# A change to a kernel

A Trainium2 kernel in Tile for eight cores. Each change is traced through the code before it is run; then its result is given, and at the end why.

## The inputs

From the reference program:

~~~python
kernel_name = 'mk_cond_seq_d1_seqx_r4_31f89e'
~~~

The reference program's inputs, by name, type and shape, before any split over the cores:

~~~text
x: bfloat16 [8, 512, 256]
cond_2048: bfloat16 [8, 512]
mask_BxSx1_fk1: bfloat16 [8, 512, 1]
L0_cond_ln_w: bfloat16 [256]
L0_cond_ln_b: bfloat16 [256]
L0_cond_Wq: bfloat16 [256, 256]
L0_cond_bq: bfloat16 [256]
L0_cond_Wk: bfloat16 [256, 256]
L0_cond_bk: bfloat16 [256]
L0_cond_Wv: bfloat16 [256, 256]
L0_cond_bv: bfloat16 [256]
L0_cond_W_emb: bfloat16 [512, 512]
L0_cond_b_emb: bfloat16 [512]
L0_cond_ln2_w: bfloat16 [256]
L0_cond_ln2_b: bfloat16 [256]
L0_cond_W_out: bfloat16 [256, 256]
L0_cond_b_out: bfloat16 [256]
~~~

## The kernel

This version passes the check below.

~~~python
from concourse import mybir, bass
from concourse.replica_groups import get_cc_xor_peer_info
BF = mybir.dt.bfloat16
F32 = mybir.dt.float32
I32 = mybir.dt.int32
ALU = mybir.AluOpType
ACTF = mybir.ActivationFunctionType
AX = mybir.AxisListType
ENG = mybir.EngineType
EPS = 1e-5
def input_shard_spec():
    b = ("core_a", "core_b", "hbm")
    return {
        "x": (b, None, None),
        "cond_2048": (b, None),
        "mask_BxSx1_fk1": (b, None, None),
    }
def accumulate(nc, items, start=True, stop=True, reopen=False):
    for i, (o, l, r) in enumerate(items):
        nc.tensor.matmul(o, l, r, start=start and i == 0, stop=stop and i == len(items) - 1, skip_group_check=reopen)
ORDER = """
st_.V.0 st_.V.1 ag.V.0 ag.V.1 st_.V.3 mcp.P st_.V.2 pw.G.0 kmask.P.0 mc_.A ag.V.3 ag.V.2 kmask.P.1 xn_.V.1
pw.G.1 xn_.V.0 xT.P.1 xn_.V.3 vcp.P xT.P.0 xn_.V.2 vb.P.1 vc_.A xev.V.0.1 xev.A.0.0 xT.P.3 xT.P.2 vb.P.0
xev.A.1.0 xev.V.1.1 qb.P.0 vmm.P.0 ce_.A kmm.P.0.0 kmm.P.0.1 vmm.P.1 kmax.V.0 kmm.P.1.0 vev.A.1 kmm.P.1.1
qmm.P.0 G_.G.0 kmax.V.1 qb.P.1 kexp.A.0 qmm.P.1 vmm.P.2 cr_.V vev.V.0 vmm.P.3 kexp.A.1 G_.G.1 ktr.P.0 qred.V.1
qmm.P.2 vev.A.3 qred.V.0 ktr.P.1 vev.A.2 qmm.P.3 ekev.V.0 qsub.P.0 ekev.A.1 qsub.P.1 qred.V.2 vcp2.P attmm.P.0
qexp.A.1 qred.V.3 attmm.P.1 qexp.A.0 vc2_.V qtr.P.1 arec.V.0 qsub.P.3 vc2p.G arec.V.1 ep.P aev.V.0 eqev.A.1
aev.V.1 qexp.A.3 qtr.P.0 em_.V ymm.P.1 eqev.A.0 qtr.P.3 dA_.V.0 dA_.G.1 qsub.P.2 yrec.V.1 Bt.G eqev.A.3 ymm.P.0
ymul.V.1 abc.P Bb_.G qexp.A.2 opre.P.3 yrec.V.0 dB_.G.0 abcev.A ysq.V.1 dB_.G.1 qtr.P.2 load.A opre.P.0 ymean.V.1
ymul.V.0 bpre.P.1 pwy.G.1 ymm.P.3 z_.V.1 bpre.P.0 d.G.1 opre.P.1 ysq.V.0 yTr.P.1 yrec.V.3 ymean.V.0 sil.A.1
ymul.V.3 pwy.G.0 eqev.A.2 z_.V.0 om.P.1 d.G.0 ymm.P.2 ysq.V.3 oev.A.1 yTr.P.0 bpre.P.3 yrec.V.2 opre.P.2
ymean.V.3 sil.A.0 ymul.V.2 pwy.G.3 z_.V.3 om.P.0 d.G.3 bpre.P.2 ysq.V.2 oev.A.0 yTr.P.3 ymean.V.2 sil.A.3 z_.V.2
pwy.G.2 om.P.3 d.V.2 oev.A.3 yTr.P.2 sil.A.2 om.P.2 oev.A.2
"""
def kernel(tc, ins, outs):
    nc = tc.nc
    out = outs[0]
    P = "L0_cond_"
    x = ins["x"]
    V, A, T, G, S = nc.vector, nc.scalar, nc.tensor, nc.gpsimd, nc.sync
    with tc.sbuf_pool(name="sb", bufs=1) as sb, tc.tile_pool(
        name="ps", bufs=1, space=bass.MemoryType.PSUM
    ) as ps:
        def tile(shape, dt, name):
            return sb.tile(shape, dt, name=name)
        tiles = {}
        def bank(name, b, shape, dt=F32):
            if name not in tiles:
                tiles[name] = ps.tile(shape, dt, tag=f"b{b}", name=name)
            return tiles[name]
        recv = [tile([128, 8, 256], BF, f"recv{t}") for t in range(4)]
        ot = [tile([128, 256], BF, f"ot{t}") for t in range(4)]
        with tc.manual_schedule(engines={ENG.PE, ENG.DVE, ENG.Activation, ENG.SP, ENG.Pool}):
            xs = [tile([128, 256], BF, "x0"), tile([128, 256], BF, "x1"), tile([128, 2, 256], BF, "x23")]
            xv = x[0].rearrange("(t p) d -> p t d", p=128)
            S.dma_start(out=xs[0][:], in_=xv[:, 0])
            S.dma_start(out=xs[1][:], in_=xv[:, 1])
            S.dma_start(out=xs[2][:], in_=xv[:, 2:4])
            X = [xs[0][:], xs[1][:], xs[2][:, 0], xs[2][:, 1]]
            vr = tile([8, 128], BF, "vr")
            vr2 = tile([8, 128], BF, "vr2")
            def rows(t, r0, name, n, eng):
                src = ins[name] if name.startswith(P) else ins[name][0]
                eng.dma_start(out=t[r0 : r0 + n, :], in_=src.rearrange("(c p) -> c p", p=128))
            def wload(name, n=2, w=256):
                t = tile([128, n, w], BF, name)
                S.dma_start(out=t[:], in_=ins[P + name].rearrange("(c p) d -> p c d", p=128))
                return t
            def bload(name):
                t = tile([128, 256], BF, name + "_b")
                S.dma_start(out=t[:], in_=ins[P + name].rearrange("(o d) -> o d", o=1).broadcast_to([128, 256]))
                return t
            wz = tile([128, 256], BF, "wz")
            mb = tile([128, 512], BF, "mb")
            V.memset(wz[:], 0.0)
            V.memset(mb[32:64, :], 1.0)
            V.memset(mb[64:128, :], 1.0)
            S.dma_start(out=mb[0:32, :], in_=ins["mask_BxSx1_fk1"][0].rearrange("t o -> o t").broadcast_to([32, 512]))
            Wk = wload("Wk")
            bvb = bload("bv")
            bqb = bload("bq")
            Wv = wload("Wv")
            Wq = wload("Wq")
            We = wload("W_emb", 4, 512)
            Wo = wload("W_out")
            bob = bload("b_out")
            pid = S.partition_id()
            A.preload_act_table_set("exp_and_others")
            rows(vr, 0, P + "ln_w", 2, G)
            rows(vr, 2, P + "ln_b", 2, G)
            rows(vr, 4, "cond_2048", 4, G)
            ident = tile([128, 128], BF, "ident")
            G.memset(ident[:], 0.0)
            G.affine_select(out=ident[:], in_=ident[:], compare_op=ALU.not_equal, fill=1.0,
                            base=0, pattern=[[-1, 128]], channel_multiplier=1)
            row0 = tile([128, 128], BF, "row0")
            V.memset(row0[:], 0.0)
            V.memset(row0[0:1, :], 1.0)
            mrow = tile([128, 128], BF, "mrow")
            V.memset(mrow[:], 0.0)
            V.memset(mrow[0:1, :], 1.0e6)
            V.memset(mrow[32:33, :], -1.0e6)
            mhalf = tile([128, 2], F32, "mhalf")
            V.memset(mhalf[:], -0.5)
            ones = tile([128, 128], BF, "ones")
            V.memset(ones[:], 1.0)
            vs = tile([128, 4, 2, 130], BF, "vs")
            V.memset(vs[:, :, :, 128:130], 1.0)
            bmask = tile([128, 128], BF, "bmask")
            att = [tile([128, 132], BF, f"att{c}") for c in range(2)]
            def late_consts():
                rows(vr2, 0, P + "b_emb", 4, G)
                rows(vr2, 4, P + "ln2_w", 2, G)
                rows(vr2, 6, P + "ln2_b", 2, G)
                G.memset(bmask[:], 0.0)
                for h in range(4):
                    G.memset(bmask[32 * h : 32 * h + 32, 32 * h : 32 * h + 32], 1.0)
                for c in range(2):
                    G.memset(att[c][:, 128:132], 0.0)
                    for h in range(4):
                        G.memset(att[c][32 * h : 32 * h + 32, 128 + h : 129 + h], 1.0)
            wp = bank("wp", 6, [128, 256])
            for i in range(14):
                T.matmul(wp[:], wz[:, 0:128], wz[:], start=True, stop=True)
            mc = tile([128, 4], F32, "mc")
            st = [tile([128, 6], F32, f"st{t}") for t in range(4)]
            mv = [tile([128, 2, 2], F32, f"mv{h}") for h in range(2)]
            rs = [tile([128, 2], F32, f"rs{h}") for h in range(2)]
            xn = [tile([128, 256], BF, f"xn{t}") for t in range(4)]
            vc = tile([128, 8], F32, "vc")
            xnT = [[tile([128, 256], BF, f"xnT{h}{c}") for c in range(2)] for h in range(2)]
            ce = tile([128, 4], F32, "ce")
            cr = tile([128, 4], F32, "cr")
            cs = tile([128, 4], BF, "cs")
            em = tile([128, 4], F32, "em")
            Bb = tile([128, 2], F32, "Bb")
            dA = [tile([128, 128], BF, f"dA{c}") for c in range(2)]
            dB = [tile([128, 128], BF, f"dB{c}") for c in range(2)]
            Abc = tile([128, 256], BF, "Abc")
            vc2 = tile([128, 8], F32, "vc2")
            nk = [tile([128, 1], F32, f"nk{c}") for c in range(2)]
            rk = [tile([128, 1], F32, f"rk{c}") for c in range(2)]
            ekT = [tile([128, 512], BF, f"ekT{c}") for c in range(2)]
            ek = [tile([128, 4, 128], BF, f"ek{c}") for c in range(2)]
            mq = [tile([128, 8], BF, f"mq{t}") for t in range(4)]
            eqn = [tile([128, 256], BF, f"eqn{t}") for t in range(4)]
            eqT = [tile([128, 2, 128], BF, f"eqT{t}") for t in range(4)]
            rq = [tile([128, 2, 4], F32, f"rq{t}") for t in range(4)]
            y = [tile([128, 2, 4, 32], BF, f"y{t}") for t in range(4)]
            sty = [tile([128, 6], F32, f"sty{t}") for t in range(4)]
            mvy = [tile([128, 2], F32, f"mvy{t}") for t in range(4)]
            r2 = [tile([128, 1], F32, f"r2{t}") for t in range(4)]
            z = [tile([128, 256], BF, f"z{t}") for t in range(4)]
            dg = [tile([128, 128], BF, f"dg{t}") for t in range(4)]
            hT = [tile([128, 2, 128], BF, f"hT{t}") for t in range(4)]
            def kT(c):
                return bank(f"kT{c}", c, [128, 512])
            def xp(h, c):
                return bank(f"xp{h}{c}", 2 + h if c else 6 + h, [128, 256], BF)
            def vp(h):
                return bank(f"vp{h}", 4 + h, [128, 2, 256])
            def qp(h):
                return bank(f"qp{h}", 2 + h, [128, 2, 256])
            def ekp(c):
                return bank(f"ekp{c}", 6 + c, [128, 4, 128], BF)
            def eqp(t):
                return bank(f"eqp{t}", 4 + t % 2, [128, 2, 128], BF)
            def ap(c):
                return bank(f"ap{c}", c, [128, 129])
            def yp(t):
                return bank(f"yp{t}", t % 2, [128, 2, 132])
            def yT(t):
                return bank(f"yT{t}", 6 + t % 2, [128, 2, 128])
            def opt(t):
                return bank(f"op{t}", (2, 3, 4, 5)[t], [128, 256])
            def lx(t, f):
                return xnT[t // 2][f][:, 128 * (t % 2) : 128 * (t % 2) + 128]
            def yf(t):
                return y[t][:].rearrange("p c h d -> p (c h d)")
            def diag(e, o, col):
                if e == "A":
                    A.activation(o[:], ident[:], ACTF.Copy, scale=col)
                else:
                    (G if e == "G" else V).tensor_scalar(o[:], ident[:], col, None, ALU.mult)
            S2 = {}
            def step(f):
                S2[f.__name__] = f
            @step
            def st_(e, t):
                V.bn_stats(st[t][:], X[t])
            @step
            def ag(e, t):
                V.bn_aggr(mv[t // 2][:, t % 2], st[t][:])
            @step
            def pw(e, h):
                G.tensor_scalar(rs[h][:], mv[h][:, :, 1], EPS, None, ALU.add)
                G.tensor_tensor(rs[h][:], rs[h][:], mhalf[:], ALU.pow)
                if h == 1:
                    late_consts()
            @step
            def xn_(e, t):
                V.tensor_scalar(xn[t][:], X[t], mv[t // 2][:, t % 2, 0:1], rs[t // 2][:, t % 2 : t % 2 + 1], ALU.subtract, ALU.mult)
            @step
            def mcp(e):
                p = bank("mcp", 6, [128, 4])
                accumulate(nc, [(p[:, t : t + 1], mb[:, 128 * t : 128 * t + 128], row0[:, 0:1]) for t in range(4)])
            @step
            def mc_(e):
                A.copy(mc[:], tiles["mcp"][:])
            @step
            def kmask(e, c):
                accumulate(nc, [(kT(c)[:], mrow[:], mb[:])], stop=False)
            @step
            def vcp(e):
                T.transpose(bank("vcp", 7, [128, 8], BF)[:], vr[:], ident[0:8, 0:8])
            @step
            def vc_(e):
                (A.copy if e == "A" else V.tensor_copy)(vc[:], tiles["vcp"][:])
            @step
            def xT(e, t):
                for c in range(2):
                    T.transpose(xp(t // 2, c)[:, 128 * (t % 2) : 128 * (t % 2) + 128], xn[t][:, 128 * c : 128 * c + 128], ident[:])
            @step
            def xev(e, h, c):
                if e == "A":
                    A.activation(xnT[h][c][:], xp(h, c)[:], ACTF.Identity, bias=vc[:, 2 + c : 3 + c], scale=vc[:, c : c + 1])
                else:
                    V.tensor_scalar(xnT[h][c][:], xp(h, c)[:], vc[:, c : c + 1], vc[:, 2 + c : 3 + c], ALU.mult, ALU.add)
            @step
            def vb(e, h):
                accumulate(nc, [(vp(h)[:, j], row0[:], bvb[:]) for j in range(2)], stop=False)
            @step
            def qb(e, h):
                accumulate(nc, [(qp(h)[:, j], row0[:], bqb[:]) for j in range(2)], stop=False)
            @step
            def kmm(e, c, h):
                accumulate(nc, [(kT(c)[:, 256 * h : 256 * h + 256], Wk[:, f, 128 * c : 128 * c + 128], xnT[h][f][:])
                                for f in range(2)], start=False, stop=h == 1)
            @step
            def vmm(e, t):
                accumulate(nc, [(vp(t // 2)[:, t % 2], lx(t, f), Wv[:, f]) for f in range(2)], start=False, stop=t % 2 == 1)
            @step
            def qmm(e, t):
                accumulate(nc, [(qp(t // 2)[:, t % 2], lx(t, f), Wq[:, f]) for f in range(2)], start=False, stop=t % 2 == 1)
            @step
            def vev(e, t):
                o, i = vs[:, t, :, 0:128], vp(t // 2)[:, t % 2].rearrange("p (c l) -> p c l", c=2)
                if e == "A":
                    A.activation(o, i, ACTF.Copy, scale=mc[:, t : t + 1])
                else:
                    V.tensor_scalar(o, i, mc[:, t : t + 1], None, ALU.mult)
            @step
            def kmax(e, c):
                V.tensor_reduce(nk[c][:], kT(c)[:], AX.X, ALU.max, negate=True)
            @step
            def kexp(e, c):
                A.activation(ekT[c][:], kT(c)[:], ACTF.Exp, bias=nk[c][:])
            @step
            def ktr(e, c):
                for t in range(4):
                    T.transpose(ekp(c)[:, t], ekT[c][:, 128 * t : 128 * t + 128], ident[:])
            @step
            def ekev(e, c):
                (A.copy if e == "A" else V.tensor_copy)(ek[c][:], ekp(c)[:])
            @step
            def attmm(e, c):
                for t in range(4):
                    T.matmul(ap(c)[:], ek[c][:, t], vs[:, t, c, 0:129], start=t == 0, stop=t == 3)
            @step
            def arec(e, c):
                V.reciprocal(rk[c][:], ap(c)[:, 128:129])
            @step
            def aev(e, c):
                V.scalar_tensor_tensor(att[c][:, 0:128], ap(c)[:, 0:128], rk[c][:], bmask[:], ALU.mult, ALU.mult)
            @step
            def qred(e, t):
                V.tensor_reduce(mq[t][:], qp(t // 2)[:, t % 2].rearrange("p (h d) -> p h d", d=32), AX.X, ALU.max, negate=True)
            @step
            def qsub(e, t):
                T.matmul(qp(t // 2)[:, t % 2].rearrange("p (h d) -> p h d", d=32), ident[:],
                         mq[t][:].unsqueeze(2).to_broadcast([128, 8, 32]), start=False, stop=True, skip_group_check=True)
            @step
            def qexp(e, t):
                A.activation(eqn[t][:], qp(t // 2)[:, t % 2], ACTF.Exp)
            @step
            def qtr(e, t):
                for c in range(2):
                    T.transpose(eqp(t)[:, c], eqn[t][:, 128 * c : 128 * c + 128], ident[:])
            @step
            def eqev(e, t):
                (A.copy if e == "A" else V.tensor_copy)(eqT[t][:], eqp(t)[:])
            @step
            def ymm(e, t):
                accumulate(nc, [(yp(t)[:, c], eqT[t][:, c], att[c][:]) for c in range(2)])
            @step
            def yrec(e, t):
                V.reciprocal(rq[t][:], yp(t)[:, :, 128:132])
            @step
            def ymul(e, t):
                V.tensor_tensor(y[t][:], yp(t)[:, :, 0:128].rearrange("p c (h d) -> p c h d", d=32),
                                rq[t][:].unsqueeze(3).to_broadcast([128, 2, 4, 32]), ALU.mult)
            @step
            def ysq(e, t):
                V.bn_stats(sty[t][:], yf(t))
            @step
            def ymean(e, t):
                V.bn_aggr(mvy[t][:], sty[t][:])
            @step
            def pwy(e, t):
                G.tensor_scalar(r2[t][:], mvy[t][:, 1:2], EPS, None, ALU.add)
                G.tensor_tensor(r2[t][:], r2[t][:], mhalf[:, 0:1], ALU.pow)
            @step
            def z_(e, t):
                (G if e == "G" else V).scalar_tensor_tensor(z[t][:], yf(t), mvy[t][:, 0:1], Abc[:], ALU.subtract, ALU.mult)
            @step
            def d(e, t):
                diag(e, dg[t], r2[t][:])
            @step
            def bpre(e, t):
                accumulate(nc, [(yT(t)[:, c], dB[c][:], ones[:]) for c in range(2)], stop=False)
            @step
            def yTr(e, t):
                accumulate(nc, [(yT(t)[:, c], z[t][:, 128 * c : 128 * c + 128], dg[t][:]) for c in range(2)], start=False)
            @step
            def opre(e, t):
                accumulate(nc, [(opt(t)[:], ident[:], X[t]), (opt(t)[:], row0[:], bob[:])], stop=False)
            @step
            def sil(e, t):
                A.activation(hT[t][:], yT(t)[:], ACTF.Silu)
            @step
            def om(e, t):
                accumulate(nc, [(opt(t)[:], hT[t][:, c], Wo[:, c]) for c in range(2)], start=False)
            @step
            def oev(e, t):
                (A.copy if e == "A" else V.tensor_copy)(ot[t][:], opt(t)[:])
            @step
            def load(e):
                A.preload_act_table(ACTF.Silu)
            @step
            def ce_(e):
                A.activation(ce[:], vc[:, 4:8], ACTF.Exp, scale=-1.0)
            @step
            def cr_(e):
                V.reciprocal(cr[:], ce[:])
            @step
            def vcp2(e):
                T.transpose(bank("vcp2", 6, [128, 8], BF)[:], vr2[:], ident[0:8, 0:8])
            @step
            def vc2_(e):
                V.tensor_copy(vc2[:], tiles["vcp2"][:])
            @step
            def ep(e):
                p = bank("ep", 7, [128, 4])
                accumulate(nc, [(p[:, j : j + 1], We[:, f, 128 * j : 128 * j + 128], cs[:, f : f + 1])
                                for j in range(4) for f in range(4)])
            @step
            def vc2p(e):
                G.tensor_scalar(vc2[:, 0:2], vc2[:, 0:2], 1.0, None, ALU.add)
            @step
            def em_(e):
                V.tensor_tensor(em[:], tiles["ep"][:], vc2[:, 0:4], ALU.add)
            @step
            def G_(e, i):
                if i == 0:
                    G.tensor_scalar(ce[:], ce[:], 1.0, None, ALU.add)
                else:
                    G.tensor_tensor(cs[:], vc[:, 4:8], cr[:], ALU.mult)
            @step
            def dA_(e, c):
                (G if e == "G" else V).tensor_scalar(dA[c][:], ident[:], em[:, c : c + 1], vc2[:, 4 + c : 5 + c], ALU.mult, ALU.mult)
            @step
            def abc(e):
                p = bank("abc", 7, [128, 256])
                accumulate(nc, [(p[:, 128 * c : 128 * c + 128], ones[:], dA[c][:]) for c in range(2)])
            @step
            def abcev(e):
                (A.copy if e == "A" else V.tensor_copy)(Abc[:], tiles["abc"][:])
            @step
            def Bt(e):
                (G if e == "G" else V).tensor_tensor(Bb[:], em[:, 0:2], vc2[:, 6:8], ALU.mult)
            @step
            def Bb_(e):
                (G if e == "G" else V).tensor_tensor(Bb[:], Bb[:], em[:, 2:4], ALU.add)
            @step
            def dB_(e, c):
                diag(e, dB[c], Bb[:, c : c + 1])
            for item in ORDER.split():
                nm, eng, *args = item.split(".")
                S2[nm](eng, *map(int, args))
        groups = ((1, 4), (4, 8))
        with tc.collective(
            replica_groups=[list(range(8))], shared_outs=[r[:] for r in recv], sems=8
        ) as cc:
            for arm in tc.SwitchCoreId([mybir.EngineType.Pool], n=128):
                rank = arm.logical % 8
                if rank == 0:
                    cc.wait_entry_barrier(synchronizes=[r[:] for r in recv])
                    for t in (1, 0, 3, 2):
                        for g, (lo, hi) in enumerate(groups):
                            tot = sum(
                                bin(get_cc_xor_peer_info(arm.logical, r, node_id_4=arm.node_id_4).peer_dma_mask).count("1")
                                for r in range(lo, hi)
                            )
                            cc.wait_inc(cc.sems[2 * t + g], tot, acquire=[recv[t][:, lo:hi]])
                else:
                    info = get_cc_xor_peer_info(arm.logical, rank, node_id_4=arm.node_id_4)
                    g = 0 if rank < 4 else 1
                    for t in (1, 0, 3, 2):
                        cc.remote_dma(recv[t][:, rank, :], ot[t][:], remote_sem=cc.sems[2 * t + g], pid=info.peer_pid,
                                      routing_id=info.peer_routing_id, dma_engine_mask=info.peer_dma_mask)
        with tc.If(pid == 0):
            for t in (1, 0, 3, 2):
                ov = out[:, 128 * t : 128 * t + 128, :].rearrange("b p d -> p b d")
                S.dma_start(out=ov[:, 0], in_=ot[t][:])
                for lo, hi in groups:
                    S.dma_start(out=ov[:, lo:hi], in_=recv[t][:, lo:hi])
~~~

## The check

Each version is built for the chip and then run in the instruction-level simulator with its race detector on. The run must end, and the outputs must be finite and agree with the reference within bounds. A version can fail by a data race, a semaphore race, a deadlock, NaN or inf, wrong values, a read of memory that it has not written, or a refusal by the build. The simulator fills memory that was never written with NaN and refuses most reads of bytes that still belong to an earlier tile. Tile gives a tile its slot at its first write; tiles of one tag take their slots in the order in which the code first writes them, while other ready work may be reordered; a deadlock over slots is found when the kernel is built. The race detector takes semaphore waits and drains, with what follows from them, as order. Queue order serves between TensorE's matmuls and transposes, except in the row-tile case below; on another engine it does not order a compute instruction's write after an earlier compute instruction's read, whatever the distance. It also counts as data races, when nothing orders them, two engines on one PSUM bank and 32-partition quadrant, reads included; two matmuls from different row tiles of one tiling mode into one bank and quadrant; and two Pool instructions in which different Q7 cores both read or both write the same 16 partitions, the cores being counted from each operand's start partition. A wait on an engine's compute instruction covers its earlier compute instructions. Most reads of SBUF or PSUM bytes last written under another tensor's name are refused, padding included.

## Change 1, to the kernel above

~~~diff
--- before.py
+++ after.py
@@ -19,18 +19,19 @@
     for i, (o, l, r) in enumerate(items):
         nc.tensor.matmul(o, l, r, start=start and i == 0, stop=stop and i == len(items) - 1, skip_group_check=reopen)
 ORDER = """
-st_.V.0 st_.V.1 ag.V.0 ag.V.1 st_.V.3 mcp.P st_.V.2 pw.G.0 kmask.P.0 mc_.A ag.V.3 ag.V.2 kmask.P.1 xn_.V.1
-pw.G.1 xn_.V.0 xT.P.1 xn_.V.3 vcp.P xT.P.0 xn_.V.2 vb.P.1 vc_.A xev.V.0.1 xev.A.0.0 xT.P.3 xT.P.2 vb.P.0
-xev.A.1.0 xev.V.1.1 qb.P.0 vmm.P.0 ce_.A kmm.P.0.0 kmm.P.0.1 vmm.P.1 kmax.V.0 kmm.P.1.0 vev.A.1 kmm.P.1.1
-qmm.P.0 G_.G.0 kmax.V.1 qb.P.1 kexp.A.0 qmm.P.1 vmm.P.2 cr_.V vev.V.0 vmm.P.3 kexp.A.1 G_.G.1 ktr.P.0 qred.V.1
-qmm.P.2 vev.A.3 qred.V.0 ktr.P.1 vev.A.2 qmm.P.3 ekev.V.0 qsub.P.0 ekev.A.1 qsub.P.1 qred.V.2 vcp2.P attmm.P.0
-qexp.A.1 qred.V.3 attmm.P.1 qexp.A.0 vc2_.V qtr.P.1 arec.V.0 qsub.P.3 vc2p.G arec.V.1 ep.P aev.V.0 eqev.A.1
-aev.V.1 qexp.A.3 qtr.P.0 em_.V ymm.P.1 eqev.A.0 qtr.P.3 dA_.V.0 dA_.G.1 qsub.P.2 yrec.V.1 Bt.G eqev.A.3 ymm.P.0
-ymul.V.1 abc.P Bb_.G qexp.A.2 opre.P.3 yrec.V.0 dB_.G.0 abcev.A ysq.V.1 dB_.G.1 qtr.P.2 load.A opre.P.0 ymean.V.1
-ymul.V.0 bpre.P.1 pwy.G.1 ymm.P.3 z_.V.1 bpre.P.0 d.G.1 opre.P.1 ysq.V.0 yTr.P.1 yrec.V.3 ymean.V.0 sil.A.1
-ymul.V.3 pwy.G.0 eqev.A.2 z_.V.0 om.P.1 d.G.0 ymm.P.2 ysq.V.3 oev.A.1 yTr.P.0 bpre.P.3 yrec.V.2 opre.P.2
-ymean.V.3 sil.A.0 ymul.V.2 pwy.G.3 z_.V.3 om.P.0 d.G.3 bpre.P.2 ysq.V.2 oev.A.0 yTr.P.3 ymean.V.2 sil.A.3 z_.V.2
-pwy.G.2 om.P.3 d.V.2 oev.A.3 yTr.P.2 sil.A.2 om.P.2 oev.A.2
+st_.V.0 st_.V.1 ag.V.0 ag.V.1 st_.V.3 ln.A.0 mcp.P st_.V.2 kmask.P.0 ex.A.0 mc_.A ag.V.3 ag.V.2 kmask.P.1
+xn_.V.1 ln.A.1 xn_.V.0 vcp.P ex.A.1 xT.P.1 vb.P.0 vc_.A xn_.V.3 xT.P.0 xn_.V.2 vb.P.1 xev.A.0.0 xT.P.3
+xev.V.0.1 xT.P.2 qb.P.1 xev.V.1.1 qb.P.0 vmm.P.0 xev.V.1.0 vmm.P.1 kmm.P.0.0 vev.V.0 kmm.P.0.1 kmm.P.1.0
+kmax.V.0 kmm.P.1.1 vev.A.1 qmm.P.2 qmm.P.0 kmax.V.1 vcp2.P kexp.A.0 qmm.P.3 qmm.P.1 vc2_.V qred.V.3 vmm.P.2
+kexp.A.1 vc2p.G vmm.P.3 qred.V.1 ktr.P.0 ce_.A qred.V.0 vev.A.3 ktr.P.1 G_.G.0 ekev.V.0 qsub.P.3 vev.A.2
+qsub.P.0 qsub.P.1 ekev.V.1 qexp.A.3 attmm.P.0 cr_.V qexp.A.0 qred.V.2 attmm.P.1 G_.G.1 qexp.A.1 qtr.P.0
+arec.V.0 ep.P arec.V.1 aev.V.0 eqev.A.0 aev.V.1 qtr.P.1 qsub.P.2 em_.V eqev.A.1 ymm.P.0 dA_.V.0 Bt.G qexp.A.2
+dA_.G.1 yrec.V.0 ymm.P.1 Bb_.V ymul.V.0 qtr.P.2 dB_.A.1 abc.P yrec.V.1 opre.P.1 eqev.V.2 ysq.A.0 yu.G.0
+ymul.V.1 dB_.G.0 ymm.P.2 abcev.A opre.P.2 cv_.V.0 ymean.V.0 load.A ysq.V.1 pwy.G.0 opre.P.0 z_.V.0 qtr.P.3
+bpre.P.1 yu.G.1 bpre.P.0 d.V.0 ymean.G.1 yrec.V.2 cv_.G.1 eqev.V.3 yTr.P.0 pwy.G.1 ymul.V.2 ymm.P.3 sil.A.0
+z_.V.1 ysq.A.2 yu.G.2 om.P.0 ymean.G.2 d.V.1 yrec.V.3 cv_.V.2 oev.A.0 yTr.P.1 ymul.V.3 bpre.P.2 pwy.G.2
+sil.A.1 z_.V.2 ysq.A.3 yu.G.3 om.P.1 d.V.2 ymean.G.3 cv_.V.3 yTr.P.2 oev.A.1 z_.V.3 opre.P.3 pwy.G.3 sil.A.2
+bpre.P.3 om.P.2 d.V.3 yTr.P.3 oev.A.2 sil.A.3 om.P.3 oev.A.3
 """
 def kernel(tc, ins, outs):
     nc = tc.nc
@@ -57,8 +58,8 @@
             S.dma_start(out=xs[1][:], in_=xv[:, 1])
             S.dma_start(out=xs[2][:], in_=xv[:, 2:4])
             X = [xs[0][:], xs[1][:], xs[2][:, 0], xs[2][:, 1]]
-            vr = tile([8, 128], BF, "vr")
-            vr2 = tile([8, 128], BF, "vr2")
+            vr = tile([4, 128], BF, "vr")
+            vr2 = tile([12, 128], BF, "vr2")
             def rows(t, r0, name, n, eng):
                 src = ins[name] if name.startswith(P) else ins[name][0]
                 eng.dma_start(out=t[r0 : r0 + n, :], in_=src.rearrange("(c p) -> c p", p=128))
@@ -85,10 +86,9 @@
             Wo = wload("W_out")
             bob = bload("b_out")
             pid = S.partition_id()
-            A.preload_act_table_set("exp_and_others")
+            A.preload_act_table_set("natural_log_exp_and_others")
             rows(vr, 0, P + "ln_w", 2, G)
             rows(vr, 2, P + "ln_b", 2, G)
-            rows(vr, 4, "cond_2048", 4, G)
             ident = tile([128, 128], BF, "ident")
             G.memset(ident[:], 0.0)
             G.affine_select(out=ident[:], in_=ident[:], compare_op=ALU.not_equal, fill=1.0,
@@ -100,8 +100,10 @@
             V.memset(mrow[:], 0.0)
             V.memset(mrow[0:1, :], 1.0e6)
             V.memset(mrow[32:33, :], -1.0e6)
-            mhalf = tile([128, 2], F32, "mhalf")
+            mhalf = tile([128, 1], F32, "mhalf")
             V.memset(mhalf[:], -0.5)
+            epsc = tile([128, 1], F32, "epsc")
+            V.memset(epsc[:], EPS)
             ones = tile([128, 128], BF, "ones")
             V.memset(ones[:], 1.0)
             vs = tile([128, 4, 2, 130], BF, "vs")
@@ -109,6 +111,7 @@
             bmask = tile([128, 128], BF, "bmask")
             att = [tile([128, 132], BF, f"att{c}") for c in range(2)]
             def late_consts():
+                rows(vr2, 8, "cond_2048", 4, G)
                 rows(vr2, 0, P + "b_emb", 4, G)
                 rows(vr2, 4, P + "ln2_w", 2, G)
                 rows(vr2, 6, P + "ln2_b", 2, G)
@@ -119,15 +122,17 @@
                     G.memset(att[c][:, 128:132], 0.0)
                     for h in range(4):
                         G.memset(att[c][32 * h : 32 * h + 32, 128 + h : 129 + h], 1.0)
+            late_consts()
             wp = bank("wp", 6, [128, 256])
             for i in range(14):
                 T.matmul(wp[:], wz[:, 0:128], wz[:], start=True, stop=True)
             mc = tile([128, 4], F32, "mc")
             st = [tile([128, 6], F32, f"st{t}") for t in range(4)]
             mv = [tile([128, 2, 2], F32, f"mv{h}") for h in range(2)]
+            lnv = [tile([128, 2], F32, f"lnv{h}") for h in range(2)]
             rs = [tile([128, 2], F32, f"rs{h}") for h in range(2)]
             xn = [tile([128, 256], BF, f"xn{t}") for t in range(4)]
-            vc = tile([128, 8], F32, "vc")
+            vc = tile([128, 4], F32, "vc")
             xnT = [[tile([128, 256], BF, f"xnT{h}{c}") for c in range(2)] for h in range(2)]
             ce = tile([128, 4], F32, "ce")
             cr = tile([128, 4], F32, "cr")
@@ -137,7 +142,7 @@
             dA = [tile([128, 128], BF, f"dA{c}") for c in range(2)]
             dB = [tile([128, 128], BF, f"dB{c}") for c in range(2)]
             Abc = tile([128, 256], BF, "Abc")
-            vc2 = tile([128, 8], F32, "vc2")
+            vc2 = tile([128, 12], F32, "vc2")
             nk = [tile([128, 1], F32, f"nk{c}") for c in range(2)]
             rk = [tile([128, 1], F32, f"rk{c}") for c in range(2)]
             ekT = [tile([128, 512], BF, f"ekT{c}") for c in range(2)]
@@ -147,16 +152,18 @@
             eqT = [tile([128, 2, 128], BF, f"eqT{t}") for t in range(4)]
             rq = [tile([128, 2, 4], F32, f"rq{t}") for t in range(4)]
             y = [tile([128, 2, 4, 32], BF, f"y{t}") for t in range(4)]
-            sty = [tile([128, 6], F32, f"sty{t}") for t in range(4)]
-            mvy = [tile([128, 2], F32, f"mvy{t}") for t in range(4)]
-            r2 = [tile([128, 1], F32, f"r2{t}") for t in range(4)]
+            sqj = [tile([128, 256], BF, f"sqj{t}") for t in range(4)]
+            sy, my, uy, ssq, cv, r2 = ([tile([128, 1], F32, f"{n}{t}") for t in range(4)]
+                                       for n in ("sy", "my", "uy", "ssq", "cv", "r2"))
             z = [tile([128, 256], BF, f"z{t}") for t in range(4)]
             dg = [tile([128, 128], BF, f"dg{t}") for t in range(4)]
             hT = [tile([128, 2, 128], BF, f"hT{t}") for t in range(4)]
             def kT(c):
                 return bank(f"kT{c}", c, [128, 512])
             def xp(h, c):
-                return bank(f"xp{h}{c}", 2 + h if c else 6 + h, [128, 256], BF)
+                if h == 1:
+                    return bank("xp1", 7, [128, 2, 256], BF)[:, c]
+                return bank(f"xp0{c}", 2 if c else 6, [128, 256], BF)[:]
             def vp(h):
                 return bank(f"vp{h}", 4 + h, [128, 2, 256])
             def qp(h):
@@ -192,11 +199,11 @@
             def ag(e, t):
                 V.bn_aggr(mv[t // 2][:, t % 2], st[t][:])
             @step
-            def pw(e, h):
-                G.tensor_scalar(rs[h][:], mv[h][:, :, 1], EPS, None, ALU.add)
-                G.tensor_tensor(rs[h][:], rs[h][:], mhalf[:], ALU.pow)
-                if h == 1:
-                    late_consts()
+            def ln(e, h):
+                A.activation(lnv[h][:], mv[h][:, :, 1], ACTF.Ln, bias=epsc[:])
+            @step
+            def ex(e, h):
+                A.activation(rs[h][:], lnv[h][:], ACTF.Exp, scale=-0.5)
             @step
             def xn_(e, t):
                 V.tensor_scalar(xn[t][:], X[t], mv[t // 2][:, t % 2, 0:1], rs[t // 2][:, t % 2 : t % 2 + 1], ALU.subtract, ALU.mult)
@@ -212,7 +219,7 @@
                 accumulate(nc, [(kT(c)[:], mrow[:], mb[:])], stop=False)
             @step
             def vcp(e):
-                T.transpose(bank("vcp", 7, [128, 8], BF)[:], vr[:], ident[0:8, 0:8])
+                T.transpose(bank("vcp", 3, [128, 4], BF)[:], vr[:], ident[0:4, 0:4])
             @step
             def vc_(e):
                 (A.copy if e == "A" else V.tensor_copy)(vc[:], tiles["vcp"][:])
@@ -223,9 +230,9 @@
             @step
             def xev(e, h, c):
                 if e == "A":
-                    A.activation(xnT[h][c][:], xp(h, c)[:], ACTF.Identity, bias=vc[:, 2 + c : 3 + c], scale=vc[:, c : c + 1])
-                else:
-                    V.tensor_scalar(xnT[h][c][:], xp(h, c)[:], vc[:, c : c + 1], vc[:, 2 + c : 3 + c], ALU.mult, ALU.add)
+                    A.activation(xnT[h][c][:], xp(h, c), ACTF.Identity, bias=vc[:, 2 + c : 3 + c], scale=vc[:, c : c + 1])
+                else:
+                    V.tensor_scalar(xnT[h][c][:], xp(h, c), vc[:, c : c + 1], vc[:, 2 + c : 3 + c], ALU.mult, ALU.add)
             @step
             def vb(e, h):
                 accumulate(nc, [(vp(h)[:, j], row0[:], bvb[:]) for j in range(2)], stop=False)
@@ -297,21 +304,29 @@
                 V.reciprocal(rq[t][:], yp(t)[:, :, 128:132])
             @step
             def ymul(e, t):
-                V.tensor_tensor(y[t][:], yp(t)[:, :, 0:128].rearrange("p c (h d) -> p c h d", d=32),
-                                rq[t][:].unsqueeze(3).to_broadcast([128, 2, 4, 32]), ALU.mult)
+                V.scalar_tensor_tensor(y[t][:], yp(t)[:, :, 0:128].rearrange("p c (h d) -> p c h d", d=32), 1.0,
+                                       rq[t][:].unsqueeze(3).to_broadcast([128, 2, 4, 32]), ALU.mult, ALU.mult, accum_out=sy[t][:])
             @step
             def ysq(e, t):
-                V.bn_stats(sty[t][:], yf(t))
+                if e == "A":
+                    A.activation(sqj[t][:], yf(t), ACTF.Square, scale=1.0 / 16, accum_out=ssq[t][:])
+                else:
+                    V.scalar_tensor_tensor(sqj[t][:], yf(t), 1.0 / 256, yf(t), ALU.mult, ALU.mult, accum_out=ssq[t][:])
             @step
             def ymean(e, t):
-                V.bn_aggr(mvy[t][:], sty[t][:])
+                (G if e == "G" else V).tensor_scalar(my[t][:], sy[t][:], 1.0 / 256, None, ALU.mult)
+            @step
+            def yu(e, t):
+                V.tensor_scalar(uy[t][:], sy[t][:], my[t][:], EPS, ALU.mult, ALU.subtract)
+            @step
+            def cv_(e, t):
+                (G if e == "G" else V).tensor_tensor(cv[t][:], ssq[t][:], uy[t][:], ALU.subtract)
             @step
             def pwy(e, t):
-                G.tensor_scalar(r2[t][:], mvy[t][:, 1:2], EPS, None, ALU.add)
-                G.tensor_tensor(r2[t][:], r2[t][:], mhalf[:, 0:1], ALU.pow)
+                G.tensor_tensor(r2[t][:], cv[t][:], mhalf[:], ALU.pow)
             @step
             def z_(e, t):
-                (G if e == "G" else V).scalar_tensor_tensor(z[t][:], yf(t), mvy[t][:, 0:1], Abc[:], ALU.subtract, ALU.mult)
+                (G if e == "G" else V).scalar_tensor_tensor(z[t][:], yf(t), my[t][:], Abc[:], ALU.subtract, ALU.mult)
             @step
             def d(e, t):
                 diag(e, dg[t], r2[t][:])
@@ -338,13 +353,13 @@
                 A.preload_act_table(ACTF.Silu)
             @step
             def ce_(e):
-                A.activation(ce[:], vc[:, 4:8], ACTF.Exp, scale=-1.0)
+                A.activation(ce[:], vc2[:, 8:12], ACTF.Exp, scale=-1.0)
             @step
             def cr_(e):
                 V.reciprocal(cr[:], ce[:])
             @step
             def vcp2(e):
-                T.transpose(bank("vcp2", 6, [128, 8], BF)[:], vr2[:], ident[0:8, 0:8])
+                T.transpose(bank("vcp2", 7, [128, 12], BF)[:], vr2[:], ident[0:12, 0:12])
             @step
             def vc2_(e):
                 V.tensor_copy(vc2[:], tiles["vcp2"][:])
@@ -364,7 +379,7 @@
                 if i == 0:
                     G.tensor_scalar(ce[:], ce[:], 1.0, None, ALU.add)
                 else:
-                    G.tensor_tensor(cs[:], vc[:, 4:8], cr[:], ALU.mult)
+                    G.tensor_tensor(cs[:], vc2[:, 8:12], cr[:], ALU.mult)
             @step
             def dA_(e, c):
                 (G if e == "G" else V).tensor_scalar(dA[c][:], ident[:], em[:, c : c + 1], vc2[:, 4 + c : 5 + c], ALU.mult, ALU.mult)
@@ -395,7 +410,7 @@
                 rank = arm.logical % 8
                 if rank == 0:
                     cc.wait_entry_barrier(synchronizes=[r[:] for r in recv])
-                    for t in (1, 0, 3, 2):
+                    for t in (0, 1, 2, 3):
                         for g, (lo, hi) in enumerate(groups):
                             tot = sum(
                                 bin(get_cc_xor_peer_info(arm.logical, r, node_id_4=arm.node_id_4).peer_dma_mask).count("1")
@@ -405,11 +420,11 @@
                 else:
                     info = get_cc_xor_peer_info(arm.logical, rank, node_id_4=arm.node_id_4)
                     g = 0 if rank < 4 else 1
-                    for t in (1, 0, 3, 2):
+                    for t in (0, 1, 2, 3):
                         cc.remote_dma(recv[t][:, rank, :], ot[t][:], remote_sem=cc.sems[2 * t + g], pid=info.peer_pid,
                                       routing_id=info.peer_routing_id, dma_engine_mask=info.peer_dma_mask)
         with tc.If(pid == 0):
-            for t in (1, 0, 3, 2):
+            for t in (0, 1, 2, 3):
                 ov = out[:, 128 * t : 128 * t + 128, :].rearrange("b p d -> p b d")
                 S.dma_start(out=ov[:, 0], in_=ot[t][:])
                 for lo, hi in groups:
~~~

### Trace

1. The hunks, in order.
 - `ORDER`: a new emission order, with new steps `ln`, `ex`, `yu`, `cv_`; `pw` leaves.
 - `vr` becomes [4,128] and `vr2` [12,128]; the cond rows move to `vr2[8:12]`.
 - The activation table set becomes `natural_log_exp_and_others`; `mhalf` becomes [128,1]; `epsc` is new.
 - `late_consts()` runs before the step list instead of inside `pw`.
 - New `lnv`; `vc` is [128,4], `vc2` [128,12]; `sty`/`mvy` give way to `sqj, sy, my, uy, ssq, cv`.
 - `xp`: the h=1 pair shares one tile in bank 7; xp00 is in bank 6 and xp01 in bank 2. `vcp` moves to bank 3, `vcp2` to bank 7.
 - `ymul` gains an accumulator output; `ysq`, `ymean`, `yu`, `cv_`, `pwy`, `z_` rebuild the second norm's statistics.
 - `ce_` and `G_` read `vc2[:, 8:12]`.
 - Send, wait and store loops run t = 0, 1, 2, 3.

2. Are all rows of `vr` and `vr2` written before the transposes? `vr`: ln_w in 0:2, ln_b in 2:4, so 4 of 4. `vr2`: b_emb 0:4, ln2_w 4:6, ln2_b 6:8, cond 8:12, so 12 of 12. The identities `ident[0:4, 0:4]` and `ident[0:12, 0:12]` match. The bf16 outputs of 4 and 12 columns have even counts, so the pairwise word write of a PE transpose, as the Trainium skill's PSUM page gives it, leaves no odd half-word. Closed.

3. First norm: `ln.A.0` reads `mv[0][:, :, 1]` after `ag.V.0 ag.V.1`. `ex.A.0` reads `lnv[0]`, and exp(-0.5·ln(var+EPS)) is the wanted reciprocal root. `ln.A.1` follows `ag.V.3 ag.V.2`, and `ex.A.1` follows it. `xn_.V.1` and `xn_.V.0` come after `ex.A.0`; `xn_.V.3` and `xn_.V.2` after `ex.A.1`. `epsc` is memset whole. Every read has an earlier writer.

4. PSUM banks, each with one slot: is a new tile written in code before the last reader of the old one?
 - Bank 6: wp, mcp (read by `mc_.A`), xp00 at `xT.P.1` (read by `xev.A.0.0`), ekp0 at `ktr.P.0` (read by `ekev.V.0`), yT0 at `bpre.P.0` (read by `sil.A.0`), yT2 at `bpre.P.2`. In order.
 - Bank 7: xp1 at `xT.P.3`, last read `xev.V.1.0`; vcp2, read by `vc2_.V`; ekp1 at `ktr.P.1`, read by `ekev.V.1`; ep, read by `em_.V`; abc, read by `abcev.A`; yT1 at `bpre.P.1`, read by `sil.A.1`; yT3 at `bpre.P.3`. In order.
 - Bank 2: xp01 (`xev.V.0.1`), qp0 at `qb.P.0` (last `qexp.A.1`), op0. Bank 3: vcp (`vc_.A`), qp1 at `qb.P.1` (last `qexp.A.2`), op1 at `opre.P.1`. In order.
 - Bank 4: vp0, eqp0, eqp2 (`eqev.V.2`), op2. Bank 5: vp1, eqp1, eqp3 (`eqev.V.3`), op3. In order.
 - Bank 0: kT0, ap0, yp0 (`ymul.V.0`), yp2 at `ymm.P.2`. Bank 1 is alike, with `ymul.V.1` before `ymm.P.3`. No slot cycle.

5. Sharing bank 7 between the halves of xp1: both readers, `xev.V.1.1` and `xev.V.1.0`, are on VectorE, after all four transposes. These bf16 transposes overwrite and do not accumulate, so the bits cleared by one do not harm another's data. Closed by `xT.P.3 ... xT.P.2 ... xev.V.1.1`.

6. Accumulation groups: `qmm.P.2 qmm.P.0 ... qmm.P.3 qmm.P.1` keeps each half's even tile before its odd one, with `stop` on the odd one. The halves sit in banks 3 and 2, so neither start clears the other's bits. `qred.V.2` comes after `qsub.P.3` but reads columns 0:256, which that matmul does not write. Closed.

7. Conditioning chain: `vc2_.V`, `vc2p.G`, `ce_.A` (8:12), `G_.G.0`, `cr_.V`, `G_.G.1`, `ep.P`, `em_.V`, then `dA_`, `Bt.G`, `Bb_.V`, `dB_`. Each reads what an earlier step wrote. `vc2p` touches only columns 0:2.

8. `ymul` as a `scalar_tensor_tensor`: is the form legal? PSUM supplies only `yp`; `rq` is in SBUF, so the one-PSUM-input rule holds. Per operand the views merge to two free dims: steps 132 and 1 for `yp`, 1 and 0 for `rq`, one run for `y`. The Trainium skill does not say how many dims this instruction takes, so this stays a minor doubt. `sy[t]` gets the row sum.

9. The second norm's statistics, t = 0. The writer of `my[0]` is `ymean`: `tensor_scalar(my[t][:], sy[t][:], 1.0 / 256, None, ALU.mult)`. Its readers are `z_` and `yu`: `V.tensor_scalar(uy[t][:], sy[t][:], my[t][:], EPS, ALU.mult, ALU.subtract)`. Does `ymean` precede `yu` in the order? The text runs `ymul.V.0 ... ysq.A.0 yu.G.0 ymul.V.1 dB_.G.0 ymm.P.2 abcev.A opre.P.2 cv_.V.0 ymean.V.0`. It does not: `yu.G.0` is emitted eight items before `ymean.V.0`, and no other line writes `my0`.

10. Could scheduling repair this? Dependencies are taken from access history in emission order, so the later `ymean` is a write after the read and must wait for `yu`. `manual_schedule` lists all five engines, and `yu` issues on VectorE whatever its label, so in VectorE's stream it also comes ahead of `ymean.V.0`. Each `my` tile has its own name and is created once, so no earlier value stands there. The read of `my0` meets bytes that nothing has written.

11. The other trips: `yu.G.1` stands before `ymean.G.1`, `yu.G.2` before `ymean.G.2`, `yu.G.3` before `ymean.G.3`. All four tiles read an unwritten `my`.

12. Downstream: `cv_` gives ssq - uy, and `pwy` takes its power. With NaN in `my`, NaN reaches `uy`, `cv`, `r2`, `dg` and the output. Apart from order, `sy*my` is 256·mean², while `ssq` is the mean of squares, so the variance formula is also off by that factor.

13. `ymean` before `z_`: `ymean.V.0 ... z_.V.0` and `ymean.G.1 ... z_.V.1` are in order, so only `yu` reads early.

14. Collective: `oev.A.0`, `.1`, `.2`, `.3` now finish in that order. Send, wait and store loops all use (0,1,2,3) with `sems[2 * t + g]` unchanged, so the counts per semaphore are the same. Closed.

15. Weighing: the first and certain fault is `yu` reading `my[t]` before `ymean` writes it, on every schedule and for all four t. The wrong variance scale would follow it, and the dims of `ymul` are only a doubt. The forecast is a read of memory never written.

Verdict before the run: it reads memory that it has not written, or goes out of bounds (chance of passing: 3 in 100).

### Result

The version read memory that it had not written, or went out of bounds.

~~~text
concourse.bass_interp.WorkerFailure: Worker process crashed during simulation: 1 (exit code 1), 2 (exit code 1), 3 (exit code 1), 4 (exit code 1), 5 (exit code 1), 6 (exit code 1), 7 (exit code 1), 8 (exit code 1)
Worker 1 raised RuntimeError: Attempt to read data for sbuf tensor my0_269 (id: 106) accessed memory that's uninitialized
(The other workers' errors are in this exception's `raised`, and on stderr.)
~~~

## Trying a fix

Step 9 found it: the message's `my0` is the tile `yu.G.0` reads before `ymean.V.0`. Moving `ymean` would leave step 12's factor. `yu` should need only `sy`: sy·sy/65536 is mean squared, and `pwy` adds `EPS`. This covers all four t.

~~~diff
--- before.py
+++ after.py
@@ -318,5 +318,5 @@
             @step
             def yu(e, t):
-                V.tensor_scalar(uy[t][:], sy[t][:], my[t][:], EPS, ALU.mult, ALU.subtract)
+                V.tensor_scalar(uy[t][:], sy[t][:], sy[t][:], 1.0 / 65536, ALU.mult, ALU.mult)
             @step
             def cv_(e, t):
@@ -324,5 +324,6 @@
             @step
             def pwy(e, t):
-                G.tensor_tensor(r2[t][:], cv[t][:], mhalf[:], ALU.pow)
+                G.tensor_scalar(r2[t][:], cv[t][:], EPS, None, ALU.add)
+                G.tensor_tensor(r2[t][:], r2[t][:], mhalf[:], ALU.pow)
             @step
             def z_(e, t):
~~~

Each `sy` is written by `ymul` before `yu` reads it, and `my` is then read only by `z_`, after `ymean`. The value under the power is mean of squares minus squared mean plus `EPS`, as the layer norm needs. No tile is added, and the add-then-power pair has the form the passing kernel used. What remains is a fault hidden behind the first, such as a race or a numeric deviation late in the kernel. Chance of passing: 85 in 100.

The patched version passed the check.

The run confirms both hunks together; neither was tested alone, and the patched version was not run on a chip. The patch cures the fault: `yu` no longer reads `my[t]`, and the variance has its right scale. It orders nothing more than the data need, but gives up a part of the change: `pwy` is again two Pool instructions, an add and a power, where the change had one.

## Why change 1 failed

The rule that decides is that most reads of bytes nothing has written are refused, this one by VectorE among them; it comes from the check. Before the change, `ymean` filled `mvy[t]` ahead of its readers `pwy` and `z_` for every t.

A chip would be harmed: by the code it would compute with leftover SBUF bytes, and the formula is wrong even with `my` written (not run).

The trace in hindsight. Step 9 decided it, and step 11 rightly extends it to all four tiles. Step 9's "eight items before" is wrong: after `yu.G.0` come `ymul.V.1`, `dB_.G.0`, `ymm.P.2`, `abcev.A`, `opre.P.2`, `cv_.V.0`, `ymean.V.0`, so `ymean.V.0` is the seventh after it. Step 12's factor of 256 recounts correctly: sy·sy/256 is 256·mean², though only the mean² term, not the whole variance, is off by it. The doubt of step 8 over the dims of `ymul` is settled for the check by the patched version, which leaves `ymul` alone; a chip is not settled by that.

To carry over. When a hand-written emission order gains a step that reads another step's result, find that result's writer in the order for every index, and check the units of the new statistic against the sum or mean it is combined with.
